# A change to a kernel

A Trainium2 kernel in raw Bass. Each change is traced through the code before it is run; then its result is given, and at the end why.

## The inputs

The reference program's inputs, by name, type and shape:

~~~text
x: float32 [1250, 768]
src: int32 [20000]
dst: int32 [20000]
L0_gnn_norm_g: float32 [768]
L0_gnn_norm_b: float32 [768]
L0_gnn_W1: float32 [768, 768]
L0_gnn_a_src1: float32 [4, 192]
L0_gnn_a_dst1: float32 [4, 192]
L0_gnn_b1: float32 [768]
L0_gnn_W2: float32 [768, 192]
L0_gnn_a_src2: float32 [2, 96]
L0_gnn_a_dst2: float32 [2, 96]
L0_gnn_b2: float32 [192]
L0_gnn_Wu: float32 [960, 768]
L0_gnn_bu: float32 [768]
L0_mix_w_qkv: float32 [768, 2304]
L0_mix_w_proj: float32 [768, 768]
L0_mix_b_proj: float32 [768]
L0_ffn_router_w: float32 [768, 8]
L0_ffn_w_gate: float32 [8, 768, 768]
L0_ffn_w_up: float32 [8, 768, 768]
L0_ffn_w_down: float32 [8, 768, 768]
L0_ffn_ws_gate: float32 [768, 384]
L0_ffn_ws_up: float32 [768, 384]
L0_ffn_ws_down: float32 [384, 768]
L0_ffn_sg_w: float32 [768, 1]
L0_ffn_sg_b: float32 [1]
~~~

## The kernel

This version passes the check below. Parts that the changes do not touch are left out, as marked.

~~~python
from contextlib import ExitStack
import concourse.bass as bass
from concourse import mybir
F32 = mybir.dt.float32
BF16 = mybir.dt.bfloat16
F16 = mybir.dt.float16
I32 = mybir.dt.int32
U32 = mybir.dt.uint32
U16 = mybir.dt.uint16
ALU = mybir.AluOpType
ACT = mybir.ActivationFunctionType
AX = mybir.AxisListType
P = 128
# ... lines 14 to 16 left out
ARENA = 52900
# ... lines 18 to 20 left out
        self.eng, self.sem, self.n = eng, sem, 0
# ... lines 22 to 25 left out
    def wait(self, but=0):
        if self.n > but:
            self.eng.wait_ge(self.sem, self.n - but)
def gps_layer(nc, x, src, dst, norm_g, norm_b, W1, a_src1, a_dst1, b1, W2, a_src2, a_dst2, b2, Wu, bu,
              w_qkv, w_proj, b_proj, router_w, w_gate, w_up, w_down, ws_gate, ws_up, ws_down, sg_w, sg_b,
              out):
    N, D = x.shape
# ... lines 33 to 50 left out
    NTM = -(-((2 * N + NE * (HP - 1)) // HP) // 2)
    assert T * NT == N and T * EC == E and T <= P and G <= 512 and NTM % 2 == 1
    assert C1 == 2 * C2 and H1 * C1 == D and NCH == 186
    with ExitStack() as ctx:
        def sem(name):
            return ctx.enter_context(nc.semaphore(name))
        arena = ctx.enter_context(nc.sbuf_tensor("arena", [P, ARENA], F32))
        ps = [ctx.enter_context(nc.psum_tensor(f"bank{i}", [P, 512], F32)) for i in range(8)]
# ... lines 59 to 71 left out
        ident = small(P)
# ... lines 73 to 214 left out
        NF = NT * D // FW
# ... lines 216 to 241 left out
        xgb = take(2 * D).rearrange("p (b n) -> p b n", b=2)
        xgT = take(2 * D).rearrange("p (b k n) -> p b k n", b=2, k=KD)
        EWW = KD * D
        EW = [(SMALL + WBO + i * EWW, SMALL + w) for i, w in enumerate((0, EWW, V12 + NT * D + KD * N + KD * HG - EWW))]
# ... lines 246 to 252 left out
        hh = take(2 * D).rearrange("p (b n) -> p b n", b=2)
        hT = take(2 * D).rearrange("p (b k n) -> p b k n", b=2, k=KD)
# ... lines 255 to 304 left out
        same = hh[:, 1, 0:P]
        block = ctx.enter_context(nc.Block())
        tp, dv, sc, pl = nc.tensor, nc.vector, nc.scalar, nc.gpsimd
        rowsplit = [(0, T // 5 * 5 - 5), (T - 5, 5)]
        def rows_dma(q, to, frm, s):
            for a, n in rowsplit:
                q.dma_start(to[a:a + n], frm[a:a + n]).then_inc(s, 16)
# ... lines 312 to 390 left out
        s_rowout = sem("rows_out")
        s_srow = [sem(f"score_row_in{b}") for b in range(2)]
        s_ab = sem("dst_rows_in")
        s_u = sem("head_u")
        s_t = sem("head_t")
        s_e = sem("head_exp")
        s_pt = sem("head_p")
        s_ptused = sem("head_p_used")
        s_hout = sem("head_out")
        s_o2p = sem("out2T_psum")
        s_o2 = sem("out2T_copied")
        s_o2ones = sem("out2T_ones")
        s_wub = sem("wub_in")
        s_fin = sem("gnn_psum")
        s_fin_taken = sem("gnn_taken")
        s_dve = sem("dve_step")
        s_pool = sem("pool_step")
        ROWSETS = [("s", 0, H1)] + [("ab", H1 + H2 + 2 * n, 2) for n in range(H1)] + [("s", H1, H2)] \
            + [("ab", H1 + H2 + 2 * n, 2) for n in range(H1, H1 + H2)]
        AB = [1, 2, 3, 4, 6, 7]
        S2 = 5
        PIECES = [(0, 4), (4, 4), (8, 2)]
        def side_mask(st):
            return 1 if 2 <= st < NT - 1 else 0
        SIDE_START1 = (0, 0, 11, 9)
        def side_layer1(h, st):
            return ((0, 1, 1, 1, 1, 1, 1, 1, 1, 0), (2, 1, 1, 1, 0, 0, 0, 0, 0, 0),
                    (2, 1, 1, 1, 1, 0, 0, 0, 0, 0), (2, 0, 0, 0, 0, 0, 0, 0, 0, 0))[h][st]
        SIDE_START2 = (3, 7, 8, 9)
        def side_layer2(h, st):
            return ((0, 1, 1, 1, 0, 0, 0, 0, 0, 0), (0,) * 10)[h][st]
        SIDE_END = 2
        AHEAD = 6
        def maxima(n, st):
            return ((0, 1, 2, 1, 2, 1, 1, 2, 1, 1), (1, 1, 1, 1, 1, 0, 1, 0, 0, 0), (1, 2, 1, 1, 1, 0, 0, 0, 0, 0),
                    (0,) * 10, (0, 1, 1, 1, 1, 0, 0, 0, 0, 0), (0,) * 10)[n][st]
        def rows_place(n):
            first = 0 if n < H1 else H1
            done = NT + AHEAD
            for m in range(first, n):
                for st in range(NT):
                    done += maxima(m, st)
                    if done >= (n - first + 1) * NT:
                        return m, st
            raise AssertionError(n)
        CHUNKS = [1, 2, 3, 0, 0, 1, 2, 3]
        NB = NF
        def mix_bank(t):
            return 6 if t == NT - 1 else 2
        def side_bank(u):
            n = sum(side_mask(st) for st in range(NT))
            return 6 + u % 2 if u < n else 5 + (u - n + 2) % 3
        assert sum(side_mask(s) for s in range(NT)) + sum(SIDE_START1) + sum(SIDE_START2) + SIDE_END + sum(
            side_layer1(h, s) for h in range(H1) for s in range(NT)) + sum(side_layer2(h, s) for h in range(H2) for s in range(NT)) == 2 * NF
        s_ws = sem("shared_weights_in")
        s_wsu = sem("shared_up_in")
        s_sgb = sem("sg_bias_in")
        s_xf = sem("xf_ready")
        s_lg = sem("logits_copied")
        s_picked = sem("picked")
        s_epre = sem("slot_psum")
        s_et = sem("expert_changes")
        s_sloti = sem("row_slots")
        s_rows = sem("rows_scattered")
        s_exin = sem("softmax_in")
        s_exout = sem("softmax_exp")
        s_sgp = sem("shared_gate_psum")
        s_sup = sem("shared_up_psum")
        s_ssil = sem("shared_silu")
        s_sh = sem("shared_h")
        s_shT = sem("shared_hT_psum")
        s_shTs = sem("shared_hT_sb")
        s_sdn = sem("shared_down_psum")
        s_sout = sem("shared_added")
        s_ew = [sem(f"expert_w{i}_in") for i in range(3)]
        s_xg = [sem(f"slot_rows_in{b}") for b in range(2)]
# ... lines 467 to 479 stand in the diff
        s_padout = sem("slot_info_padded")
        s_tokid = sem("token_ids")
        s_gate = sem("gates_ready")
        s_info = sem("slot_info_scattered")
        s_infoin = sem("slot_info_in")
        s_accz = sem("acc_cleared")
        s_accin = sem("out_rows_in")
        s_accout = sem("out_rows_added")
        def over_tiles(eng, tile):
            tile(0, 0)
            tile(1, 1)
            with eng.Fori(1, NTM // 2 - 1) as i:
                tile(2 * i, 0)
                tile(2 * i + 1, 1)
            for j in range(NTM - 3, NTM):
                tile(j, j % 2)
        def first_two(j):
            return isinstance(j, int) and j < 2
        def use(j, b):
            return (j - b) // 2 + 1 if isinstance(j, int) else None
        def wait_use(eng, s, j, b, each, ago=0):
            if isinstance(j, int):
                eng.wait_ge(s, each * ((j - b) // 2 + 1 - ago))
            else:
                eng.wait_ge(s, (j - b) * (each // 2) + each * (1 - ago))
        def ffn_sync(sp):
            sp.wait_ge(s_ptused, NT * (H1 + H2))
            sp.wait_ge(s_fe, 2 * NF)
            sp.dma_start(wsg[:, :, HS:HS + NE], router_w.rearrange("(k p) n -> p k n", p=P)).then_inc(s_ws, 16)
            sp.dma_start(wsg[:, :, HS + NE:HG], sg_w.rearrange("(k p) n -> p k n", p=P),
                         allow_slow_non_contiguous=True).then_inc(s_ws, 16)
            sp.dma_start(wsg[:, :, 0:HS], ws_gate.rearrange("(k p) n -> p k n", p=P)).then_inc(s_ws, 16)
            sp.dma_start(wsd[:, :, :], ws_down.rearrange("(k p) n -> p k n", p=P)).then_inc(s_ws, 16)
            sp.wait_ge(s_zero, 16 * (NTM + 1))
            sp.dma_start(sgb[0:T], sg_b.partition_broadcast(T)).then_inc(s_sgb, 16)
            sp.wait_ge(s_fin, 2 * NT)
            sp.dma_start(wsu, ws_up.rearrange("(k p) n -> p k n", p=P)).then_inc(s_wsu, 16)
            def load_expert(b, i):
                w = (w_gate, w_up, w_down)[i]
                sp.dma_start(ew[b][i], w[(NE - 1) * b].rearrange("(k p) n -> p k n", p=P)).then_inc(s_ew[i], 16)
            load_expert(0, 0)
            load_expert(0, 1)
            def store_rows(t):
                sp.wait_ge(s_sout, 2 * (t + 1))
                rows_dma(sp, out_rows[:, t].rearrange("p (c n) -> p c n", n=FW), x2[0:T, t], s_fout)
            for t in range(2):
                store_rows(t)
            sp.wait_ge(s_rows, 16 * 2 * NT)
            load_expert(1, 0)
            for t in range(2, 4):
                store_rows(t)
            sp.wait_ge(s_sup, NT)
            load_expert(1, 1)
            load_expert(1, 2)
            sp.wait_ge(s_sh, NT)
            load_expert(0, 2)
            for t in range(4, NT):
                store_rows(t)
            sp.wait_ge(s_info, 16 * 2 * NT)
            sp.wait_ge(s_padout, 16)
            sp.dma_start(slot_info[0:HP], info_dram.rearrange("(j h p) c -> p j h c", h=2, p=HP)).then_inc(s_infoin, 16)
            sp.dma_start(info_last, info_dram[(NTM - 1) * P:NTM * P]).then_inc(s_infoin, 16)
            sp.wait_ge(s_et, 2)
            sp.wait_ge(s_fout, 32 * NT)
            for c in range(NB1):
                at_step = sp.value_load(change_i[0:1, 0, c:c + 1], min_val=0, max_val=NTM)
                e = sp.value_load(change_i[0:1, 1, c:c + 1], min_val=0, max_val=NE - 1)
                to = [sp.value_load(change_i[0:1, 2 + i, c:c + 1], min_val=0, max_val=ARENA - EWW) for i in range(3)]
                for i, (w, done, each) in enumerate(((w_gate, s_g, 2), (w_up, s_up, 2), (w_down, s_y, 1))):
                    sp.wait_ge(s_ew[i], 16 * (c + 2))
                    if i == 2:
                        sp.wait_ge(s_ew[0], 16 * (c + 3))
                    sp.wait_ge(done, at_step * each + 1)
                    sp.dma_start(arena[:, bass.ds(to[i], EWW)].rearrange("p (k n) -> p k n", k=KD),
                                 w[bass.ds(e, 1)].rearrange("e (k p) n -> p (e k) n", p=P)).then_inc(s_ew[i], 16)
            for i in range(3):
# ... lines 556 to 598 left out
            pl.indirect_dma_start(out[:, :], ids, accb[:, 0], None, bounds_check=N - 1, oob_is_err=False).then_inc(s_accout, 16)
            pool.wait_ge(s_accout, 16 * (2 * NTM - 1))
        def ffn_pe(pe, xf_turn):
            pe.wait_ge(s_ws, 64)
            def shared_gate(t):
                pe.wait_ge(s_xta, XA + t + 1)
                pe.wait_ge(s_xtd, t + 1)
                if t >= 2:
                    pe.wait_ge(s_lg, t - 1)
                for k in range(KD):
                    ins = tp.matmul(ps[t % 2][0:T, 0:HG], xfT[:, k, t * T:(t + 1) * T], wsg[:, k, :],
                                    start=(k == 0), stop=(k == KD - 1))
                ins.then_inc(s_sgp, 1)
            def shared_up(t):
                if t >= 2:
                    pe.wait_ge(s_sh, t - 1)
                elif t == 0:
                    pe.wait_ge(s_wsu, 16)
                for k in range(KD):
                    ins = tp.matmul(ps[2 + t % 2][0:T, 0:HS], xfT[:, k, t * T:(t + 1) * T], wsu[:, k, :],
                                    start=(k == 0), stop=(k == KD - 1))
                ins.then_inc(s_sup, 1)
            def shared_turn(t):
                pe.wait_ge(s_sh, t + 1)
                if t >= 2:
                    pe.wait_ge(s_shTs, t - 1)
                for k in range(KS):
                    ins = tp.transpose(ps[4 + t % 2][:, k * T:(k + 1) * T], sg_h[0:T, t % 2, k * P:(k + 1) * P], ident[0:T, 0:T])
                ins.then_inc(s_shT, 1)
            def shared_down(t):
                pe.wait_ge(s_shTs, t + 1)
                for hf in range(2):
                    if t >= 1:
                        pe.wait_ge(s_sout, 2 * (t - 1) + hf + 1)
                    for k in range(KS):
                        ins = tp.matmul(ps[6 + hf][0:T, 0:384], sg_hT[:, t % 2, k, :], wsd[:, k, hf * 384:(hf + 1) * 384],
                                        start=(k == 0), stop=(k == KS - 1))
                    ins.then_inc(s_sdn, 1)
            for t in range(NT):
                if t + 3 < NT:
                    xf_turn(t + 3)
                shared_gate(t)
            shared_up(0)
            pe.wait_ge(s_picked, 1)
            for t in range(NT):
                ins = tp.matmul(ps[6][0:NE, 0:1], picked[0:T, t, :], ones_b[0:T, 0:1], start=(t == 0), stop=(t == NT - 1))
            ins.then_inc(s_cnt, 1)
            shared_up(1)
            pe.wait_ge(s_chunks, 2)
            tp.matmul(ps[6][0:T, 8:9 + NE], ech_b[0:NE, 0:1].to_broadcast([NE, T]), tri[0:NE, 0:NE + 1],
                      start=True, stop=True).then_inc(s_starts, 1)
            pe.wait_ge(s_startrow, 3)
            o = ps[5][0:T, 0:NT * NE].rearrange("p (t e) -> p t e", t=NT)
            tp.matmul(o, tri[0:T, 0:T], picked[0:T], start=True, stop=False)
            for t in range(NT - 1):
                n = NT - 1 - t
                tp.matmul(o[:, t + 1:NT], ones_b[0:T, 0:T], picked[0:T, t:t + 1].to_broadcast([T, n, NE]),
                          start=False, stop=False)
            tp.matmul(o, ones_b[0:1, 0:T], estart[0:1, 0:NE].unsqueeze(1).to_broadcast([1, NT, NE]),
                      start=False, stop=True).then_inc(s_epre, 1)
            shared_up(2)
            shared_turn(0)
            pe.wait_ge(s_sloti, 1)
            for t in range(3, NT):
                shared_up(t)
                shared_turn(t - 2)
                shared_down(t - 3)
            for t in range(NT, NT + 3):
                if t - 2 < NT:
                    shared_turn(t - 2)
                shared_down(t - 3)
            pe.wait_ge(s_sout, 2 * NT)
            def x_transposes(j, b):
                wait_use(pe, s_xg[b], j, b, 16)
                for i in range(2):
                    for k in range(3):
                        ins = tp.transpose(ps[6 + i][:, k * P:(k + 1) * P], xgb[:, b, (3 * i + k) * P:(3 * i + k + 1) * P], ident)
# ... lines 676 to 686 stand in the diff
                                    ew[h][i][:, k, n * 384:(n + 1) * 384], start=(k == 0), stop=(k == KD - 1))
# ... lines 688 to 715 stand in the diff
            pe.wait_ge(s_et, 2)
            x_transposes(0, 0)
            over_tiles(pe, tile)
            pe.wait_ge(s_last, 4)
            for o in range(2):
                tp.matmul(ps[7 - o][:, 0:384], same, gs[:, 1, o * 384:(o + 1) * 384], start=True, stop=True).then_inc(s_last, 1)
        def ffn_act(act):
            def take_xf(t):
                act.wait_ge(s_xt, 2 * (NT + t) + 1)
                sc.activation(xfT[:, 0:3, t * T:(t + 1) * T], ps[4][:, 0:3 * T].rearrange("p (k n) -> p k n", k=3),
                              ACT.Copy).then_inc(s_xta, 1)
            act.wait_ge(s_stats, 5)
            sc.activation(std[0:T, 0:5], mv[0:T, 0:5, 1], ACT.Sqrt, bias=epst[0:T]).then_inc(s_std, 1)
            for t in range(3):
                take_xf(t)
            act.wait_ge(s_stats, 6)
            sc.activation(std[0:T, 5:NT], mv[0:T, 5:NT, 1], ACT.Sqrt, bias=epst[0:T]).then_inc(s_std, 1)
            for t in range(NT):
                if t + 3 < NT:
                    take_xf(t + 3)
                act.wait_ge(s_sgp, t + 1)
                sc.activation(sg_s[0:T, t], ps[t % 2][0:T, 0:HS], ACT.Silu).then_inc(s_ssil, 1)
            act.wait_ge(s_exin, 1)
            sc.activation(ex[0:T], ex[0:T], ACT.Exp)
            sc.activation(ex2[0:T], ex2[0:T], ACT.Exp).then_inc(s_exout, 1)
            act.wait_ge(s_sgb, 16)
            sc.activation(alpha[0:T], lg[0:T, :, NE], ACT.Sigmoid, bias=sgb[0:T]).then_inc(s_exout, 1)
            for t in range(NT):
                act.wait_ge(s_shT, t + 1)
                if t >= 2:
                    act.wait_ge(s_sdn, 2 * (t - 1))
                sc.activation(sg_hT[:, t % 2].rearrange("p k n -> p (k n)"), ps[4 + t % 2][:, 0:KS * T], ACT.Copy).then_inc(s_shTs, 1)
            def load_x(j, b):
                act.dma_start(xgb[:, b], xg_dram[bass.ds(j * P, P)]).then_inc(s_xg[b], 16)
            def take_x(j, b):
                for i in range(2):
                    act.wait_ge(s_slot_xT, 2 * j + 1 + i)
                    sc.activation(xgT[:, b, 3 * i:3 * i + 3].rearrange("p k n -> p (k n)"), ps[6 + i][:, 0:384],
                                  ACT.Copy).then_inc(s_xTs, 1)
# ... lines 755 to 769 stand in the diff
            act.wait_ge(s_rows, 16 * 2 * NT)
            load_x(0, 0)
            load_x(1, 1)
            take_x(0, 0)
            over_tiles(act, tile)
        def ffn_dve(dve, step, add_out, mean_var):
            stt = dv.scalar_tensor_tensor
            def normalise(t):
                dv.tensor_scalar(xf[0:T, t].rearrange("p (c n) -> p c n", n=FW), x2[0:T, t], mv[0:T, t, 0:1], rstd[0:T, t:t + 1], ALU.subtract, ALU.mult)\
                    .then_inc(s_xf, 1)
            def take_xf(t):
                dve.wait_ge(s_xt, 2 * (NT + t) + 2)
                dv.tensor_copy(xfT[:, 3:6, t * T:(t + 1) * T], ps[5][:, 0:3 * T].rearrange("p (k n) -> p k n", k=3)).then_inc(s_xtd, 1)
            def logits(t):
                dve.wait_ge(s_ssil, t + 1)
                dv.tensor_copy(lg[0:T, t], ps[t % 2][0:T, HS:HG]).then_inc(s_lg, 1)
            for t in range(5):
                add_out(t)
            mean_var(0, 5).then_inc(s_stats, 1)
            add_out(5)
            dve.wait_ge(s_std, 5)
            step(dv.reciprocal(rstd[0:T, 0:5], std[0:T, 0:5]))
            step.wait()
            normalise(0)
            normalise(1)
            add_out(6)
            normalise(2)
            take_xf(0)
            add_out(7)
            normalise(3)
            take_xf(1)
            add_out(8)
            normalise(4)
            take_xf(2)
            add_out(9)
            mean_var(5, NT).then_inc(s_stats, 1)
            take_xf(3)
            dve.wait_ge(s_std, 6)
            step(dv.reciprocal(rstd[0:T, 5:NT], std[0:T, 5:NT]))
            step.wait()
            normalise(5)
            take_xf(4)
            normalise(6)
            take_xf(5)
            normalise(7)
            dve.wait_ge(s_zero, 16 * (NTM + 1))
            logits(0)
            normalise(8)
            logits(1)
            take_xf(6)
            normalise(9)
            logits(2)
            take_xf(7)
            logits(3)
            take_xf(8)
            logits(4)
            take_xf(9)
            for t in range(5, NT):
                logits(t)
            dve.wait_ge(s_lg, NT)
            for t in range(NT):
                step(dv.max(mx8[0:T, t], lg[0:T, t, 0:NE]))
            step.wait()
            for t in range(NT):
                step(dv.max_index(ix8[0:T, t], mx8[0:T, t], lg[0:T, t, 0:NE]))
            step.wait()
            step(dv.tensor_copy(ixf[0:T], ix8[0:T, :, 0:2].rearrange("p t k -> p k t")))
            step.wait()
            for k in range(2):
                step(dv.tensor_tensor(oh[0:T, k], iota[0:T, 0:NE].unsqueeze(1).to_broadcast([T, NT, NE]),
                                      ixf[0:T, k].unsqueeze(2).to_broadcast([T, NT, NE]), ALU.is_equal))
            step.wait()
            dv.tensor_tensor(picked[0:T], oh[0:T, 0], oh[0:T, 1], ALU.add).then_inc(s_picked, 1)
            m0 = mx8[0:T, :, 0:1]
            step(dv.tensor_tensor(ex[0:T], lg[0:T, :, 0:NE], m0.to_broadcast([T, NT, NE]), ALU.subtract))
            dv.tensor_tensor(ex2[0:T], mx8[0:T, :, 0:2], m0.to_broadcast([T, NT, 2]), ALU.subtract).then_inc(s_exin, 1)
            def shared_h(t):
# ... lines 847 to 917 left out
            step(dv.tensor_tensor(slotf[0:T], slotf[0:T], slot_c[0:T], ALU.add))
            step(dv.tensor_scalar(slot_c[0:T], slot_c[0:T], -4.0, chb_[0:T, 1:2], ALU.mult, ALU.add))
            step.wait()
            step(dv.tensor_tensor(slot_c[0:T], slot_c[0:T], slot_d[0:T], ALU.mult))
            step.wait()
            dv.tensor_tensor(sloti[0:T], slotf[0:T], slot_c[0:T], ALU.add).then_inc(s_sloti, 1)
            def order_changes():
                ids = iota[0:1, 1:NE]
                step(dv.tensor_scalar(chu[0:1], cht[0:1], float(NTM), None, ALU.is_ge))
                step(dv.tensor_tensor(che[0:1], ids, isr[0:1], ALU.subtract))
                step(dv.tensor_scalar(chk[0:1], ids, -2.0, 15.0, ALU.mult, ALU.add))
                step.wait()
                step(dv.tensor_tensor(chk[0:1], chk[0:1], isr[0:1], ALU.mult))
                step.wait()
                step(dv.tensor_tensor(chk[0:1], chk[0:1], ids, ALU.add))
                step(dv.tensor_scalar(chc[0:1], cht[0:1], 16.0, None, ALU.mult))
                step.wait()
                step(dv.tensor_tensor(chk[0:1], chk[0:1], chc[0:1], ALU.add))
                step.wait()
                step(dv.tensor_tensor(chm[0:1], chk[0:1].unsqueeze(1).to_broadcast([1, NB1, NB1]),
                                      chk[0:1].unsqueeze(2).to_broadcast([1, NB1, NB1]), ALU.is_lt))
                step(dv.tensor_tensor(stepm[0:1], cht[0:1].unsqueeze(1).to_broadcast([1, NTM, NB1]),
                                      iota[0:1, 0:NTM].unsqueeze(2).to_broadcast([1, NTM, NB1]), ALU.is_le))
                step.wait()
                step(dv.tensor_reduce(chr_[0:1], chm[0:1], AX.X, ALU.add))
                step(dv.tensor_reduce(stepw[0:1], stepm[0:1], AX.X, ALU.add))
            def list_changes():
                step.wait()
                step(dv.tensor_tensor(cho[0:1], chr_[0:1].unsqueeze(1).to_broadcast([1, NB1, NB1]),
                                      iota[0:1, 0:NB1].unsqueeze(2).to_broadcast([1, NB1, NB1]), ALU.is_equal))
                dv.tensor_scalar(loads_i[0:1], stepw[0:1], 16.0, 32.0, ALU.mult, ALU.add).then_inc(s_et, 1)
                step(stt(out=cht[0:1], in0=chu[0:1], scalar=-2.0, in1=cht[0:1], op0=ALU.mult, op1=ALU.add))
                for v in range(5):
                    what = (cht, che)[v] if v < 2 else chc
                    if v >= 2:
                        to = EW[v - 2]
                        step(dv.tensor_scalar(chc[0:1], isr[0:1], float(to[1] - to[0]), float(to[0]), ALU.mult, ALU.add))
                        step.wait()
                        step(stt(out=chc[0:1], in0=chu[0:1], scalar=float(SPARE[v - 2] - to[0]), in1=chc[0:1],
                                 op0=ALU.mult, op1=ALU.add))
                    step.wait()
                    step(dv.tensor_tensor(chm[0:1], cho[0:1], what[0:1].unsqueeze(1).to_broadcast([1, NB1, NB1]), ALU.mult))
                    step.wait()
                    step(dv.tensor_reduce(chv[0:1], chm[0:1], AX.X, ALU.add))
                    step.wait()
                    ins = dv.tensor_copy(change_i[0:1, v], chv[0:1])
                    if v < 4:
                        step(ins)
                ins.then_inc(s_et, 1)
            def gates():
                step(dv.tensor_reduce(esum[0:T], ex[0:T], AX.X, ALU.add))
                step.wait()
                step(dv.reciprocal(erec[0:T], esum[0:T]))
                step.wait()
                step(dv.tensor_tensor(pk[0:T], ex2[0:T], erec[0:T].unsqueeze(2).to_broadcast([T, NT, 2]), ALU.mult))
                step.wait()
                step(dv.tensor_reduce(psum2[0:T], pk[0:T], AX.X, ALU.add))
                step.wait()
                step(dv.reciprocal(prec[0:T], psum2[0:T]))
                step(dv.tensor_scalar(oma[0:T], alpha[0:T], -1.0, 1.0, ALU.mult, ALU.add))
                step.wait()
                step(dv.tensor_tensor(prec[0:T], prec[0:T], oma[0:T], ALU.mult))
                step.wait()
                dve.wait_ge(s_tokid, 1)
                for k in range(2):
                    dv.tensor_tensor(token_info[0:T, k, :, 0], pk[0:T, :, k], prec[0:T], ALU.mult).then_inc(s_gate, 1)
            shared_h(2)
            dve.wait_ge(s_exout, 2)
            for t in range(3, NT):
                shared_h(t)
                shared_out(t - 3)
                if t == 3:
                    gates()
                if t == 4:
                    order_changes()
                if t == 5:
# ... lines 994 to 999 stand in the diff
                    dve.wait_ge(s_silu, 2 * j + 1 + i)
# ... lines 1001 to 1009 stand in the diff
                dve.wait_ge(s_accin, 16 * (2 * j + h + 1))
                for o in range(2):
                    cols = accb[0:HP, h, o * 384:(o + 1) * 384]
# ... lines 1013 to 1019 stand in the diff
                dv.tensor_copy(gs[:, 1, 384:768], ps[5][:, 0:384]).then_inc(s_last, 1)
                dve.wait_ge(s_accin, 16 * (2 * NTM - 1))
                for o in range(2):
# ... lines 1023 to 1039 stand in the diff
            sp.dma_start(ei[0:T, 0:EC], src.rearrange("(p c) -> p c", p=T)).then_inc(s_edges, 16)
            sp.dma_start(ei[0:T, EC:2 * EC], dst.rearrange("(p c) -> p c", p=T)).then_inc(s_edges, 16)
            def rows_in(g):
                rows_dma(sp, xs[0:T, 2 * g:2 * g + 2], x_rows[:, 2 * g:2 * g + 2], s_x[g])
            def key_weights(hf, done):
                sp.dma_start(wkv[:, 0, :, hf * 384:(hf + 1) * 384],
                             w_qkv[:, D + hf * 384:D + (hf + 1) * 384].rearrange("(k p) n -> p k n", p=P)).then_inc(done, 16)
            rows_in(0)
            key_weights(0, s_wb[0])
            rows_in(1)
            key_weights(1, s_wk1)
            for g in range(2, 5):
                rows_in(g)
            sp.dma_start(wkv[:, 1], w_qkv[:, 2 * D:3 * D].rearrange("(k p) n -> p k n", p=P)).then_inc(s_wb[1], 16)
            sp.wait_ge(s_const, 9)
            sp.dma_start(table_dram.rearrange("(p c) o -> p (c o)", p=P), zeros[:, 0:NCH]).then_inc(s_zero, 16)
            for j in range(NTM):
                sp.dma_start(xg_dram[j * P:(j + 1) * P], zeros).then_inc(s_zero, 16)
            sp.wait_ge(s_xta, XA)
            sp.dma_start(w1[:, :, :], W1.rearrange("(k p) n -> p k n", p=P)).then_inc(s_w1, 16)
            for h in range(H2):
                sp.dma_start(w2x[0:C2, :, h * (C2 + 1):h * (C2 + 1) + C2],
                             W2[:, h * C2:(h + 1) * C2].rearrange("(q p) n -> p q n", p=C2)).then_inc(s_w1, 16)
            sp.dma_start(a2bc[0:C2, 0:2 * C2], a_src2.rearrange("h c -> (h c)").partition_broadcast(C2)).then_inc(s_w1, 16)
            sp.dma_start(a2bc[0:C2, 2 * C2:4 * C2], a_dst2.rearrange("h c -> (h c)").partition_broadcast(C2)).then_inc(s_w1, 16)
            sp.dma_start(xnT_dram, xnT.rearrange("p k n -> p (k n)")).then_inc(s_spill, 16)
            sp.wait_ge(s_scat, 16 * NSC)
            sp.dma_start(scattered, table_dram.rearrange("(p c) o -> p (c o)", p=P)).then_inc(s_scin, 16)
            sp.wait_ge(s_tabin, 3)
            sp.wait_ge(s_w2a, 3)
            sp.dma_start(wq[:, :, :], w_qkv[:, 0:D].rearrange("(k p) n -> p k n", p=P)).then_inc(s_wq, 16)
            def load_chunk(w, i):
                c = CHUNKS[i]
                sp.dma_start(wchunk[:, i % 2], w[:, c * FW:(c + 1) * FW].rearrange("(k p) n -> p k n", p=P)).then_inc(s_wb[i % 2], 16)
            def load_xrow(u):
                t, c = u % NT, CHUNKS[u // NT]
                if u >= NX:
                    if u - NX < NB:
                        sp.wait_ge(s_mst[u % NX], 32 * (u // NX))
                    else:
                        sp.wait_ge(s_fe, u - NX + 1)
                rows_dma(sp, xrow[0:T, u % NX], x_rows[:, t, c * FW:(c + 1) * FW], s_xrow[u % NX])
            def load_result(c):
                sp.wait_ge(s_ptused, (c + 1) * NT)
                rows_dma(sp, x2[0:T, :, c], mixed_dram[:, :, c * FW:(c + 1) * FW], s_x[c])
            sp.wait_ge(s_qps, KD * NG)
            sp.wait_ge(s_mixps, NT)
            sp.wait_ge(s_acc, NCH)
            load_chunk(w_proj, 0)
            load_chunk(w_proj, 1)
            for u in range(NX - 1):
                load_xrow(u)
            for u in range(NF):
                t, c = u % NT, CHUNKS[u // NT]
                sp.wait_ge(s_fe, u + 1)
                if u < NB:
                    rows_dma(sp, mixed_dram[:, t, c * FW:(c + 1) * FW], xrow[0:T, u % NX], s_mst[u % NX])
                if u + NX - 1 < NF:
                    load_xrow(u + NX - 1)
                if t == NT - 1 and u // NT + 2 < NF // NT:
                    load_chunk(w_proj, u // NT + 2)
            sp.dma_start(xnT2.rearrange("p k n -> p (k n)"), xnT_dram).then_inc(s_spill, 16)
            for i in (4, 5):
                load_chunk(Wu[0:D], i)
            for b in range(NX):
                sp.wait_ge(s_mst[b], 32 * len(range(b, NB, NX)))
            load_result(0)
            load_result(1)
            load_result(2)
            sp.wait_ge(s_fe, 5 * NT)
            load_chunk(Wu[0:D], 6)
            load_result(3)
            sp.wait_ge(s_fe, 6 * NT)
            load_chunk(Wu[0:D], 7)
            sp.wait_ge(s_big, H1 + H2)
            for h in range(H2):
                sp.dma_start(wub[0:C2, h], Wu[D + h * C2:D + (h + 1) * C2]).then_inc(s_wub, 16)
# ... lines 1117 to 1120 left out
        def _(pool):
            step = Chain(pool, s_pool)
            pl.memset(rowsin, 0.0).then_inc(s_rowz, 1)
            step(pl.memset(ident, 0.0))
# ... lines 1125 to 1131 left out
            pl.affine_select(out=ident, in_=ident, compare_op=ALU.not_equal, fill=1.0, base=0,
# ... lines 1133 to 1157 left out
        def _(pe):
            pe.wait_ge(s_const, 9)
            pe.wait_ge(s_cin, 96)
            tp.transpose(ps[7][:, 0:38], rowsin[0:38, :], ident[0:38, 0:38]).then_inc(s_colps, 1)
            def turn_x(t):
                pe.wait_ge(s_xn, t + 1)
                for hf in range(2):
                    if t:
                        pe.wait_ge(s_xta, 2 * (t - 1) + hf + 1)
                    for i in range(3):
                        k = 3 * hf + i
                        ins = tp.transpose(ps[2 + hf][:, i * T:(i + 1) * T], xs[0:T, t, k * P:(k + 1) * P], ident[0:T, 0:T])
                    ins.then_inc(s_xt, 1)
# ... lines 1171 to 1232 left out
            turn_x(0)
            turn_x(1)
            key_product(0, 0)
            key_product(1, 0)
            turn_x(2)
            turn_x(3)
# ... lines 1239 to 1244 left out
            for t in range(4, NT):
                turn_x(t)
# ... lines 1247 to 1280 left out
            def w1_turn(h, i):
# ... lines 1282 to 1288 left out
                for b in range(3):
                    ins = tp.transpose(ps[i % 2][0:C2, b * P:(b + 1) * P], w1[:, 3 * (i % 2) + b, c:c + C2], ident)
# ... lines 1291 to 1357 left out
            def turn_rows(i, col):
# ... lines 1359 to 1367 left out
                tp.transpose(ps[5][0:ROWSETS[i][2] * NT, 0:T], col, ident[0:T, 0:T]).then_inc(s_rowps, 1)
            def turn_mix(t):
                pe.wait_ge(s_mixn, 2 * t + 2)
                for hf in range(2):
# ... lines 1372 to 1375 left out
                    for i in range(3):
                        k = 3 * hf + i
                        ins = tp.transpose(ps[4 + hf][:, i * T:(i + 1) * T], mixrow[0:T, t % 2, k * P:(k + 1) * P], ident[0:T, 0:T])
# ... lines 1379 to 1406 left out
            def side_units(n):
                for _ in range(n):
# ... lines 1409 to 1424 left out
                    frm = mixT if u < NF else xnT2
                    for k in range(KD):
                        ins = tp.matmul(ps[side_bank(u)][0:T, 0:FW], frm[:, k, t * T:(t + 1) * T], wchunk[:, c % 2, k, :],
# ... lines 1428 to 1433 left out
            for st in range(NT):
# ... lines 1435 to 1437 left out
                for dt in range(NT):
                    ins = tp.transpose(ps[(st % 2) * 3 + dt // 4][0:T, (dt % 4) * T:(dt % 4 + 1) * T],
                                       tbuf[0:T, st % 2, dt * T:(dt + 1) * T], ident[0:T, 0:T])
# ... lines 1441 to 1467 left out
            def turn_out(h, i):
# ... lines 1469 to 1473 left out
                for d in range(m):
                    ins = tp.transpose(ps[bank][0:C2, d * T:(d + 1) * T], out2[0:T, a + d, h, :], ident[0:T, 0:T])
# ... lines 1476 to 1504 left out
            def xf_turn(t):
                pe.wait_ge(s_xf, t + 1)
                for hf in range(2):
                    if t:
                        pe.wait_ge((s_xta, s_xtd)[hf], (XA, 0)[hf] + t)
                    for i in range(3):
                        k = 3 * hf + i
                        ins = tp.transpose(ps[4 + hf][:, i * T:(i + 1) * T], xf[0:T, t, k * P:(k + 1) * P], ident[0:T, 0:T])
# ... lines 1513 to 1520 left out
        def _(act):
# ... lines 1522 to 1530 left out
            sc.activation(cols, ps[7][:, 0:38], ACT.Copy).then_inc(s_cols, 1)
            def ln_std(n):
                lo, hi = LN_GROUPS[n]
                act.wait_ge(s_stats, n + 1)
                sc.activation(std[0:T, lo:hi], mv[0:T, lo:hi, 1], ACT.Sqrt, bias=epst[0:T]).then_inc(s_std, 1)
            def take_x(t):
                for hf in range(2):
                    act.wait_ge(s_xt, 2 * t + hf + 1)
                    sc.activation(xnT[:, 3 * hf:3 * hf + 3, t * T:(t + 1) * T],
                                  ps[2 + hf][:, 0:3 * T].rearrange("p (k n) -> p k n", k=3), ACT.Copy).then_inc(s_xta, 1)
            def key_exp(t, hf):
# ... lines 1542 to 1545 left out
                sc.activation(kexp[0:T, i % 2], ps[i % 2][0:T, 0:384], ACT.Exp)
                sc.activation(krelu[0:T, i % 2], ps[i % 2][0:T, 0:384], ACT.Relu).then_inc(s_kexp, 1)
            ln_std(0)
            take_x(0)
            take_x(1)
# ... lines 1551 to 1553 left out
            take_x(2)
            take_x(3)
# ... lines 1556 to 1560 left out
            for t in range(4, NT):
                take_x(t)
            act.wait_ge(s_stats, 4)
            sc.activation(std2[0:T], var2[0:T], ACT.Sqrt, bias=epst[0:T]).then_inc(s_std, 1)
            for t in range(NT):
                if t == 2:
                    act.wait_ge(s_rankfree, RJ)
                    act.wait_ge(s_starts, 2)
                    sc.activation(words(SMALL + COUNTS, CW16)[0:T], zeros[0:T, 0:1].to_broadcast([T, CW16]), ACT.Copy).then_inc(s_cz, 1)
                for hf in range(2):
# ... lines 1571 to 1573 left out
                    sc.activation(vbuf[0:T, t % 2, 3 * hf:3 * hf + 3, 0:P], ps[2 + hf][0:T, 0:384].rearrange("p (k n) -> p k n", k=3),
                                  ACT.Copy).then_inc(s_vsb, 1)
# ... lines 1576 to 1578 left out
            def take_w1t(h, i):
# ... lines 1580 to 1582 left out
                sc.activation(w1T[0:C2, h % 2, i // 2, 0:384], ps[0][0:C2, 0:384], ACT.Copy).then_inc(s_w1ta, 1)
# ... lines 1584 to 1587 left out
            for h in range(H1):
                for kp in range(3):
                    g = 3 * h + kp
                    if g % 2 == 0:
                        act.wait_ge(s_w12p, g + 1)
                        sc.activation(w12x[:, 2 * kp:2 * kp + 2, h, :], ps[2][:, 0:2 * VW].rearrange("p (k n) -> p k n", k=2),
                                      ACT.Copy).then_inc(s_w12a, 1)
# ... lines 1595 to 1599 left out
            for k in range(KD):
                act.wait_ge(s_biasp, k + 2)
                sc.activation(w12x[:, k], w12x[:, k], ACT.Copy, scale=gcol[:, k:k + 1]).then_inc(s_w12s, 1)
            def take_mixT(t):
                for hf in range(2):
                    act.wait_ge(s_mixTp, 2 * t + hf + 1)
                    sc.activation(mixT[:, 3 * hf:3 * hf + 3, t * T:(t + 1) * T],
                                  ps[4 + hf][:, 0:3 * T].rearrange("p (k n) -> p k n", k=3), ACT.Copy).then_inc(s_mixT, 1)
            def take_rows(i):
# ... lines 1609 to 1612 left out
                sc.activation(rowst[0:n * NT, 0:T], ps[5][0:n * NT, 0:T], ACT.Copy).then_inc(s_row, 1)
# ... lines 1614 to 1631 left out
            for g in range(NG):
                for mb in range(KD):
# ... lines 1634 to 1639 left out
                    sc.activation(qexp[:, q % 2], ps[q % 2][:, 0:QN], ACT.Exp)
                    sc.activation(qrelu[:, q % 2], ps[q % 2][:, 0:QN], ACT.Relu).then_inc(s_qexp, 1)
                    if g and mb % 3 == 2:
                        take_mixT(2 * (g - 1) + mb // 3)
            def count_floats(st):
                if st >= 2:
                    act.wait_ge(s_mskT, st - 1)
                sc.activation(tbuf[0:T, st % 2], counts[0:T, st, 0:N], ACT.Copy).then_inc(s_cf, 1)
# ... lines 1648 to 1660 left out
            def lower(n, st):
# ... lines 1662 to 1667 left out
                sc.activation(tbuf[0:T, j % NTB3], abbuf[0:T, n % 2, 0], ACT.Identity, bias=s02[0:T, n % 2, st:st + 1]).then_inc(s_u, 1)
            def heads(H, first, aside):
# ... lines 1670 to 1672 left out
                for n in range(first, first + H):
                    for st in range(NT):
# ... lines 1675 to 1679 left out
                        sc.activation(tbuf[0:T, j % NTB3], tbuf[0:T, j % NTB3], ACT.Exp).then_inc(s_e, 1)
# ... lines 1681 to 1688 left out
            def take_out(h, i):
                a, m = PIECES[i]
                act.wait_ge(s_o2p, 3 * h + i + 1)
                sc.activation(out2T[0:C2, h, a * T:(a + m) * T], ps[4 if h == 0 else (0, 1, 4)[i]][0:C2, 0:m * T], ACT.Identity,
# ... lines 1693 to 1706 left out
        def _(dve):
# ... lines 1708 to 1903 left out
            for t in range(NT):
                dv.tensor_copy(counts[0:T, t, t * T:(t + 1) * T], ident[0:T, 0:T]).then_inc(s_cz, 1)
# ... lines 1906 to 2183 left out
~~~

## The check

Each version is built for the chip and then run in the instruction-level simulator with its race detector on. The run must end, and the outputs must be finite and agree with the reference within bounds. A version can fail by a data race, a semaphore race, a deadlock, NaN or inf, wrong values, a read of memory that it has not written, or a refusal by the build. The simulator fills memory that was never written with NaN and refuses most reads of bytes that still belong to an earlier tile.

## Change 1, to the kernel above

~~~diff
--- before.py
+++ after.py
@@ -467,13 +467,12 @@
         s_g = sem("gate_psum")
         s_up = sem("up_psum")
         s_slot_xT = sem("slot_xT_psum")
-        s_ht = sem("hT_psum")
         s_y = sem("y_psum")
         s_silu = sem("silu_ready")
         s_xTs = sem("slot_xT_sb")
         s_h = sem("h_ready")
-        s_hTa = sem("hT_copied_act")
-        s_hTs = sem("hT_copied_dve")
+        s_hTs = sem("hT_sb")
+        s_xTd = sem("slot_xT_turned")
         s_yd = sem("y_added")
         s_last = sem("last_step")
         s_fout = sem("out_rows_written")
@@ -676,11 +675,6 @@
                         if isinstance(j, int) and j == 0 and 3 * i + k < 4 and k < 2 and (i, k) != (1, 1):
                             ins.then_inc((s_g, s_up, s_y)[2 * i + k], 1)
                     ins.then_inc(s_slot_xT, 1)
-            def h_transposes(j, b, i):
-                pe.wait_ge(s_h, 2 * j + 1 + i)
-                for k in range(3):
-                    ins = tp.transpose(ps[i][:, k * P:(k + 1) * P], hh[:, b, (3 * i + k) * P:(3 * i + k + 1) * P], ident)
-                ins.then_inc(s_ht, 1)
             def product(bank, frm, b, k, i, n):
                 for h in range(2):
                     ins = tp.matmul(ps[bank][HP * h:HP * h + HP, 0:384], frm[:, b, k, HP * h:HP * h + HP],
@@ -688,28 +682,25 @@
                 return ins
             def tile(j, b):
                 loads = pe.value_load(loads_i[0:1, bass.ds(j, 1)], min_val=32, max_val=16 * (NB1 + 2))
-                pe.wait_ge(s_xTs, 2 * j + 2)
+                if isinstance(j, int) and j == 0:
+                    pe.wait_ge(s_xTs, 2)
+                else:
+                    pe.wait_ge(s_xTd, j)
                 for m in range(2):
                     pe.wait_ge(s_ew[m], loads)
                     for i in range(2):
                         for k in range(KD):
                             ins = product(2 * m + i, xgT, b, k, m, i)
                         ins.then_inc((s_g, s_up)[m], 1)
-                h_transposes(j, b, 0)
-                if not (isinstance(j, int) and j == NTM - 1):
-                    x_transposes(j + 1, 1 - b)
-                else:
+                if isinstance(j, int) and j == NTM - 1:
                     pe.wait_ge(s_last, 1)
                     tp.transpose(ps[6][:, 0:P], rows_f.to_broadcast([P, P]), ident).then_inc(s_slot_xT, 1)
-                h_transposes(j, b, 1)
                 pe.wait_ge(s_ew[2], loads)
                 if not (isinstance(j, int) and j == 0):
                     pe.wait_ge(s_yd, 4 * j)
                 for k in range(KD):
-                    if k == 0:
-                        pe.wait_ge(s_hTa, j + 1)
-                    if k == 3:
-                        pe.wait_ge(s_hTs, j + 1)
+                    if k % 3 == 0:
+                        pe.wait_ge(s_hTs, 2 * j + 1 + k // 3)
                     for o in range(2):
                         ins = product(4 + o, hT, b, k, 2, o)
                 ins.then_inc(s_y, 1)
@@ -755,15 +746,15 @@
             def tile(j, b):
                 last = isinstance(j, int) and j == NTM - 1
                 if not (isinstance(j, int) and j + 2 >= NTM):
+                    if not (isinstance(j, int) and j == 0):
+                        act.wait_ge(s_xTd, j)
                     load_x(j + 2, b)
                 for i in range(2):
                     act.wait_ge(s_g, 2 * j + 2 + i)
+                    if i == 0 and not (isinstance(j, int) and j < 2):
+                        act.wait_ge(s_h, 2 * j - 2)
                     sc.activation(gs[:, b, i * 384:(i + 1) * 384], ps[i][:, 0:384], ACT.Silu).then_inc(s_silu, 1)
-                act.wait_ge(s_ht, 2 * j + 1)
-                sc.activation(hT[:, b, 0:3].rearrange("p k n -> p (k n)"), ps[0][:, 0:384], ACT.Copy).then_inc(s_hTa, 1)
-                if not last:
-                    take_x(j + 1, 1 - b)
-                else:
+                if last:
                     act.wait_ge(s_h, 2 * j)
                     act.wait_ge(s_y, j + 2)
                     sc.activation(gs[:, 1, 0:384], ps[4][:, 0:384], ACT.Copy).then_inc(s_last, 1)
@@ -994,6 +985,12 @@
                     list_changes()
             for t in range(NT - 3, NT):
                 shared_out(t)
+            Q = 32
+            def turn_blocks(to, rows, r):
+                for f in range(P // Q):
+                    frm = rows[r * Q:(r + 1) * Q].rearrange("p (k f c) -> p f k c", f=P // Q, c=Q)[:, f]
+                    ins = dv.transpose(to[f * Q:(f + 1) * Q, :, r * Q:(r + 1) * Q], frm)
+                return ins
             def take_h(j):
                 b = j % 2
                 for i in range(2):
@@ -1001,9 +998,16 @@
                     dve.wait_ge(s_up, 2 * j + 2 + i)
                     dv.tensor_tensor(hh[:, b, i * 384:(i + 1) * 384], ps[2 + i][:, 0:384], gs[:, b, i * 384:(i + 1) * 384],
                                      ALU.mult).then_inc(s_h, 1)
-            def take_hT(j):
-                dve.wait_ge(s_ht, 2 * j + 2)
-                dv.tensor_copy(hT[:, j % 2, 3:6].rearrange("p k n -> p (k n)"), ps[1][:, 0:384]).then_inc(s_hTs, 1)
+                    dve.wait_ge(s_h, 2 * j + 1 + i)
+                    for r in range(P // Q):
+                        ins = turn_blocks(hT[:, b, 3 * i:3 * i + 3], hh[:, b, i * 384:(i + 1) * 384], r)
+                    ins.then_inc(s_hTs, 1)
+            def turn_x(j):
+                b = j % 2
+                dve.wait_ge(s_xg[b], 16 * (j // 2 + 1))
+                for r in range(P // Q):
+                    ins = turn_blocks(xgT[:, b], xgb[:, b], r)
+                ins.then_inc(s_xTd, 1)
             def add_rows(j, h):
                 if h == 0:
                     dve.wait_ge(s_y, j + 2)
@@ -1013,7 +1017,7 @@
                     stt(out=cols, in0=ps[4 + o][HP * h:HP * h + HP, 0:384], scalar=slot_info[0:HP, j, h, 0:1], in1=cols,
                         op0=ALU.mult, op1=ALU.add).then_inc(s_yd, 1)
             def last_rows():
-                dve.wait_ge(s_slot_xT, 2 * NTM + 1)
+                dve.wait_ge(s_slot_xT, 3)
                 dv.tensor_scalar(same, ps[6][:, 0:P], rows_f[:, 0:1], info_last[:, 0:1], ALU.is_equal, ALU.mult).then_inc(s_last, 1)
                 dve.wait_ge(s_h, 2 * NTM - 2)
                 dve.wait_ge(s_y, NTM + 1)
@@ -1023,17 +1027,18 @@
                     dve.wait_ge(s_last, 5 + o)
                     cols = accb[:, 0, o * 384:(o + 1) * 384]
                     dv.tensor_tensor(cols, cols, ps[7 - o][:, 0:384], ALU.add).then_inc(s_yd, 1)
+            turn_x(1)
             for j in range(NTM - 1):
                 take_h(j)
-                take_hT(j)
                 if j == 0:
                     dve.wait_ge(s_infoin, 32)
                     dv.tensor_copy(rows_f, info_last[:, 1:2].bitcast(I32)).then_inc(s_last, 1)
                     dve.wait_ge(s_last, 1)
+                if j + 2 < NTM:
+                    turn_x(j + 2)
                 add_rows(j, 0)
                 add_rows(j, 1)
             take_h(NTM - 1)
-            take_hT(NTM - 1)
             last_rows()
         @block.sync
         def _(sp):
~~~

### Trace

1. Hunks in order.
 - Semaphores: `s_ht`, `s_hTa` go; `s_hTs` is renamed "hT_sb"; `s_xTd` is new.
 - PE: `h_transposes` (banks 0, 1) is removed.
 - PE `tile`: waits `s_xTs >= 2` for j = 0, else `s_xTd >= j`; no `x_transposes(j+1)`; the down product waits `s_hTs` at k = 0 and k = 3.
 - ACT `tile`: `load_x` waits `s_xTd >= j`; silu waits `s_h >= 2j-2` for j >= 2; the hT copy and `take_x(j+1)` go.
 - DVE: `turn_blocks` (32x32 transposes); `take_h` now also fills hT; `turn_x` fills xgT; `take_hT` goes.
 - `last_rows` waits `s_slot_xT >= 3`.
 - DVE loop: `turn_x(1)` before it, `turn_x(j+2)` between `take_h(j)` and `add_rows(j, 0)`.

2. Indices of `turn_blocks`. For x, `rows` is [128, 768]; `rows[r*Q:(r+1)*Q]` is [32, 768], split into k = 6, f = 4, c = 32. `[:, f]` leaves [32, 6, 32] with steps 128 and 1. The destination `to[f*Q:(f+1)*Q, :, r*Q:(r+1)*Q]` is also [32, 6, 32]. A per-block transpose puts row r*32+p, column k*128+f*32+c at partition f*32+c, plane k, position r*32+p. That is the layout the PE transpose plus copy gave: `xgT[q, k, n] = x[n, 128k+q]`. For h, `hh[:, b, i*384:...]` has k = 3 and goes to planes 3i..3i+2. All 16 (r, f) pairs are visited, so all 128x128 positions of each plane are written.

3. Is the instruction legal? The Trainium skill's VectorE page gives DVE transpose as 32x32 blocks, SBUF to SBUF; both dims here are multiples of 32. Start partitions are 0, 32, 64 or 96. There is one tensor input, so the two-input quadrant hang does not apply. Partitions come from dim 0 and later dims step along the row. The data is F32 in and out. Whether the builder takes the 3-D pattern as a run of blocks is not shown; the skill does not say. This stays a residual risk without evidence of a fault.

4. RAW inside `take_h`. The multiply carries `then_inc(s_h, 1)`, and `dve.wait_ge(s_h, 2 * j + 1 + i)` precedes the transposes. Tile 0: waits 1 and 2; tile 5: 11 and 12. Per tile s_h rises by exactly 2, so the own-engine read is fenced.

5. Completion signal. `ins` returned is the last of 16 transposes, and only it increments `s_hTs`. VectorE's queue is strict FIFO and the pipe is flushed between ops. The printed code relies on the same form on ACT (`ex` exp without an increment, then `ex2` with `s_exout`). Counts: tile j gives 2j+1, then 2j+2. PE waits `2 * j + 1 + k // 3` at k = 0 and 3: for j = 0, 1 and 2; for j = 7, 15 and 16. These match planes 0-2 and 3-5.

6. hT buffer reuse. hT[:, b] at tile j was last read by PE's down product of tile j-2. s_y starts at 1 from the seed in `x_transposes(0, 0)`, so tile j-2's product takes it to j. DVE ran `add_rows(j-1, 0)` with `s_y >= j+1` before `take_h(j)`. Ordered. hh[:, b] is read only by DVE transposes of j-2, whose s_hTs feeds that same s_y, so the overwrite is ordered too.

7. xgT reuse. `turn_x(j+2)` overwrites buffer j%2 after `take_h(j)`, whose second half waits `s_up >= 2j+3`. s_up is seeded with 1 and gains 2 per tile, so 2j+3 is the end of tile j's up products; gate products precede them, and the TensorE page says matmuls complete in program order. j = 0: 3. The write by ACT's `take_x(0, 0)` is ordered through `s_xTs >= 2` on PE. Reader: PE tile j waits `s_xTd >= j`; `turn_x(1)` gives 1, `turn_x(j)` gives j. Good for j = 1, a loop trip and NTM-1.

8. Does `turn_x(1)` come too early for bytes that held an earlier phase? It follows every `shared_out`, and `s_xg[1] >= 16` implies ACT passed `s_rows`, so the row scatters are over and PE's shared products (behind `s_sdn`) are consumed. ACT's previous write into xgT's other half was ordered by `s_sout` and `s_et` from this same DVE stream. The overlay map is left out in part; no printed line makes a conflict.

9. xgb reuse. ACT issues `load_x(j+2, b)` after `s_xTd >= j`, when DVE has read tile j. For j = 0 the reader is PE, and `take_x(0, 0)` waited `s_slot_xT` 1 and 2. `turn_x(j)` waits `16 * (j//2 + 1)`: j = 1: 16; j = 2: 32 on buffer 0; j = 3: 32 on buffer 1. One DMA is outstanding per semaphore, because the next load waits s_xTd. No semaphore race.

10. gs reuse. The removed `s_ht` wait used to order silu behind the earlier multiply. Now `act.wait_ge(s_h, 2 * j - 2)`: after tile j-2 s_h is 2(j-1). For j = 2 it is 2; symbolic j starts at 2. Closed.

11. PSUM. Banks 0, 1 in tile j+1: PE's own `s_hTs >= 2j+2` in tile j follows both multiplies, hence both silus. Banks 2, 3 follow by the same chain. Banks 4, 5: `s_yd >= 4j` is kept. Bank 6: the last transpose follows take_x(0) through `s_xTs`.

12. Deadlock? The cycle to test: DVE at iteration j waits s_xg for tile j+2; ACT issues that load at the head of tile j after `s_xTd >= j`, set at iteration j-2. ACT then needs s_g of tile j, which needs s_xTd j. `take_h(j)` precedes `turn_x(j+2)`, and from DVE's iteration j PE's down product needs only s_hTs from `take_h`, so add_rows is reachable. Last loads: the Fori ends at j = NTM-4, and NTM-3 loads NTM-1; `j + 2 < NTM` guards `turn_x` equally.

13. Tail. s_slot_xT is 2 from tile 0 and 1 from the rows transpose, 3. `same` aliases hh[:, 1], last read by transposes of NTM-2 (odd); `add_rows(NTM-2, 0)` waited s_y = NTM, which follows s_hTs. s_last still counts 1, then 4 before the final matmuls. Removed names could only survive in left-out lines.

14. Weighing. No count is off and each removed wait has a replacement. The riskiest access is the early DVE write of xgT; `dve.wait_ge(s_up, 2 * j + 2 + i)` closes it for the running loop. The leftover doubts are the 3-D transpose form and the unseen overlay. The forecast is a pass.

Verdict before the run: it passes the check (chance of passing: 77 in 100).

### Result

The version passed the check. It also gave the right result on a Trainium2 chip.

## Why change 1 passed

A near version failed with a semaphore race:

~~~text
SemaphoreRace: DVE (I-12856) increments semaphore 240:slot_xT_sb from 2 to 4 and is not ordered after Activation (I-7214)'s wait for it >= 2, which can be met by Activation (I-7210) (incremented it to 1), Activation (I-7212) (incremented it to 2) and also by this update: on hardware the wait may pass after either.
~~~

From that version to this one:

~~~diff
--- before.py
+++ after.py
@@ -473,4 +473,5 @@
         s_h = sem("h_ready")
         s_hTs = sem("hT_sb")
+        s_xTd = sem("slot_xT_turned")
         s_yd = sem("y_added")
         s_last = sem("last_step")
@@ -682,5 +683,8 @@
             def tile(j, b):
                 loads = pe.value_load(loads_i[0:1, bass.ds(j, 1)], min_val=32, max_val=16 * (NB1 + 2))
-                pe.wait_ge(s_xTs, 2 * j + 2)
+                if isinstance(j, int) and j == 0:
+                    pe.wait_ge(s_xTs, 2)
+                else:
+                    pe.wait_ge(s_xTd, j)
                 for m in range(2):
                     pe.wait_ge(s_ew[m], loads)
@@ -743,5 +747,6 @@
                 last = isinstance(j, int) and j == NTM - 1
                 if not (isinstance(j, int) and j + 2 >= NTM):
-                    act.wait_ge(s_xTs, 2 * j + 2)
+                    if not (isinstance(j, int) and j == 0):
+                        act.wait_ge(s_xTd, j)
                     load_x(j + 2, b)
                 for i in range(2):
@@ -1003,5 +1008,5 @@
                 for r in range(P // Q):
                     ins = turn_blocks(xgT[:, b], xgb[:, b], r)
-                ins.then_inc(s_xTs, 2)
+                ins.then_inc(s_xTd, 1)
             def add_rows(j, h):
                 if h == 0:
~~~

The easiest place to break was the handover of xgT from ACT to DVE. ACT fills tile 0 through `take_x(0, 0)`, whose two activations raise `s_xTs` to 2. DVE fills every later tile through `turn_x`. `turn_x(1)` runs before the DVE loop behind `dve.wait_ge(s_xg[b], 16 * (j // 2 + 1))` alone, so nothing orders it against ACT's two copies.

The near version let `turn_x` end in `ins.then_inc(s_xTs, 2)`. The message names that: DVE I-12856 raises slot_xT_sb from 2 to 4, unordered after ACT I-7214's wait for 2, which I-7210 and I-7212 are also meant to meet. The wait is likely `act.wait_ge(s_xTs, 2 * j + 2)` at j = 0. PE's first-tile wait had the same flaw, though the message does not name it: 2 could mean tile 1 turned and tile 0 not.

Here `ins.then_inc(s_xTd, 1)` leaves `s_xTs` with ACT as its only incrementer, so PE's `pe.wait_ge(s_xTs, 2)` means tile 0. `s_xTd` is raised by DVE alone, in the order 1, 2, and so on, so `>= j` means tile j. ACT's first load needs no such wait: `take_x(0, 0)` already waited `s_slot_xT` 1 and 2, after PE's last read of that half. The rule, one meaning per awaited value, comes from the message.

The trace in hindsight. The forecast was right. Steps 7 and 9 carry the decision with the right values for `s_xTs` and `s_xTd`, but neither asks whether one semaphore has two unordered incrementers, the risk the near run exposes.

Step 9 says one DMA is outstanding "because the next load waits s_xTd"; `load_x(2, 0)` does not, and is ordered by `s_slot_xT`.

Step 5's "the pipe is flushed between ops" is no general rule: the VectorE page lets an op that is not held start earlier. Here each transpose after the first of its 16 changes its output quadrant, so by that page's model each of those is held, the last one included.

Step 8 leaned on an overlay map left out, step 13 on unseen lines for removed names. The result settles step 3's doubt: the build took the 3-D transposes, and the chip's result was right.

To carry over. When a buffer's filling moves from one engine to another after the first trip, check that every awaited semaphore value can be reached only by the increments it stands for; two unordered incrementers, where a wait counts one and not the other and the other could help meet it before the counted increments have all landed, need two semaphores or an order that puts the uncounted increment after the wait or after the increments that the wait counts.
